# A change to a kernel

A Trainium2 kernel in raw Bass. Each change is traced through the code before it is run; then its result is given, and at the end why.

## The inputs

From the reference program:

~~~python
kernel_name = 'mk_xattn_seq_d2_seqx_r8_737aa5'
~~~

The reference program's inputs, by name, type and shape:

~~~text
x: float32 [16, 128, 256]
ctx_2048: float32 [16, 128, 256]
mask_Bx1xSxS2_ff0: float32 [16, 1, 128, 128]
L0_xattn_Wq: float32 [256, 256]
L0_xattn_bq: float32 [256]
L0_xattn_Wk: float32 [256, 64]
L0_xattn_bk: float32 [64]
L0_xattn_Wv: float32 [256, 64]
L0_xattn_bv: float32 [64]
L0_xattn_Wo: float32 [256, 256]
L0_xattn_bo: float32 [256]
L0_xattn_gamma: float32 [256]
L0_xattn_beta: float32 [256]
L1_xattn_Wq: float32 [256, 256]
L1_xattn_bq: float32 [256]
L1_xattn_Wk: float32 [256, 64]
L1_xattn_bk: float32 [64]
L1_xattn_Wv: float32 [256, 64]
L1_xattn_bv: float32 [64]
L1_xattn_Wo: float32 [256, 256]
L1_xattn_bo: float32 [256]
L1_xattn_gamma: float32 [256]
L1_xattn_beta: float32 [256]
~~~

## The kernel

This version passes the check below. Lines that stand in the diff are not repeated here, as marked.

~~~python
from contextlib import ExitStack
import concourse.bass as bass
import numpy as np
from concourse import mybir
F32 = mybir.dt.float32
BF16 = mybir.dt.bfloat16
I32 = mybir.dt.int32
ALU = mybir.AluOpType
ACT = mybir.ActivationFunctionType
AX = mybir.AxisListType
P = 128
LAYERS, BATCH, L, S, D = 2, 16, 128, 128, 256
HEADS, KV, HD = 32, 8, 8
GROUP = HEADS // KV
KT = D // P
UNITS = LAYERS * BATCH
PARTS = 3
TERM_ROWS = PARTS * PARTS * HD
STACK_ROWS = TERM_ROWS + PARTS
RING = 4
HALF = KV // 2
KVD = KV * HD
# ... lines 23 to 44 stand in the diff
        def sem(name):
            return ctx.enter_context(nc.semaphore(name))
        def sems(name, count):
            return [sem(f"{name}{n}") for n in range(count)]
# ... lines 49 to 63 stand in the diff
        awake = sb("awake", [P, 4 * P], BF16)
        qT = sb("qT", [P, 2, KT * L], F32)
        kT = sb("kT", [P, 2, S], F32)
        q_rest = sb("q_rest", [P, 2, KT * L], F32)
        k_rest = sb("k_rest", [P, 2, S], F32)
        q_parts = sb("q_parts", [P, 2, PARTS, KT * L], BF16)
        k_parts = sb("k_parts", [P, 2, PARTS, S], BF16)
# ... lines 71 to 82 stand in the diff
        z = sb("z", [P, D], F32)
        stats = sb("stats", [P, 6], F32)
        mean_var = sb("mean_var", [P, 2], F32)
        var_eps = sb("var_eps", [P, 1], F32)
        minus_half = sb("minus_half", [P, 1], F32)
        rstd = sb("rstd", [P, 1], F32)
# ... lines 89 to 118 stand in the diff
        max_rows_loaded = sems("max_rows_loaded", 2)
        y_left = sems("y_left", 2)
        awake_set = sem("awake_set")
        ident_step = sem("ident_step")
        consts_set = sem("consts_set")
# ... lines 124 to 152 stand in the diff
        ln_step = sem("ln_step")
        yT_ready = sem("yT_ready")
        yT_copied = sem("yT_copied")
        def split(engine, f, rest, parts, step, done):
            engine.tensor_tensor(rest, f, parts[0], ALU.subtract).then_inc(step, 1)
            engine.tensor_tensor(parts[1], f, parts[0], ALU.subtract).then_inc(step, 1)
            engine.wait_ge(step, done + 2)
            engine.tensor_tensor(parts[2], rest, parts[1], ALU.subtract).then_inc(step, 1)
        def split_qk(engine, u):
            two = u % 2
            need(engine, qk_read, reads_before(u) + 4)
            split(engine, qT[:, two], q_rest[:, two], [q_parts[:, two, n] for n in range(PARTS)],
                  q_split[two], PARTS * (u // 2))
            if u < BATCH:
# ... lines 167 to 186 stand in the diff
                sp.dma_start(q_scratch[u].rearrange("a p n -> p a n"), q_parts[:, two]).then_inc(q_stored[two], 16)
                if u < BATCH:
                    sp.wait_ge(k_split[two], PARTS * (u // 2 + 1))
                    for part in range(PARTS):
                        sp.dma_start(k_scratch[u, :, :, part].rearrange("a d (h s) -> (a d) h s", h=KV),
                                     k_parts[:, two, part]).then_inc(k_stored[two], 16)
            def load_stacks(u):
                layer, b = place(u)
                slot, two = u % RING, u % 2
                need(sp, scoresT_ready, KV * (u - RING + 1))
                if u < RING:
                    sp.wait_ge(k_padded, 1)
                sp.wait_ge(q_stored[two], 16 * (u // 2 + 1))
                sp.dma_start(q_stack[0:TERM_ROWS, slot].rearrange("p h l -> p (h l)"),
                             q_scratch[u].rearrange("a (d h) n -> (a d) (h n)", d=HD).unsqueeze(1)
                             .broadcast_to([PARTS * HD, PARTS, HEADS * L])).then_inc(stacks_loaded[slot], 16)
                if layer == 0:
                    sp.wait_ge(k_stored[two], 16 * PARTS * (u // 2 + 1))
                sp.dma_start(k_stack[0:TERM_ROWS, slot].rearrange("p h l -> p (h l)"),
                             k_scratch[b, layer].rearrange("d a n -> (d a) n").partition_broadcast(PARTS)
                             ).then_inc(stacks_loaded[slot], 16)
# ... lines 208 to 217 stand in the diff
            for t in range(-AHEAD, UNITS + 5):
                if live(t - 1):
                    load_max_rows(t - 1)
                if BATCH <= t - 4 < UNITS:
                    store_y(t - 4)
                if live(t + 2):
# ... lines 224 to 242 stand in the diff
                sp.wait_ge(k_stored[two], 16 * PARTS * BATCH // 2)
        @block.gpsimd
        def _(pool):
            nc.gpsimd.memset(awake[:], 0.0).then_inc(awake_set, 1)
            nc.gpsimd.memset(identf[:], 0.0).then_inc(ident_step, 1)
# ... lines 248 to 258 stand in the diff
                    pool.wait_ge(consts_set, 1)
                done = LN_STEPS * u
                pool.wait_ge(norm_step, NORM_STEPS * (u + 1))
                nc.gpsimd.tensor_tensor(rstd[:], var_eps[:], minus_half[:], ALU.pow).then_inc(ln_step, 1)
                pool.wait_ge(ln_step, done + 1)
                nc.gpsimd.tensor_scalar(normed[:], z[:], mean_var[:, 0:1], rstd[:, 0:1],
                                        ALU.subtract, ALU.mult).then_inc(ln_step, 1)
                pool.wait_ge(ln_step, done + 2)
                nc.gpsimd.tensor_tensor(scaled[:], normed[:], rows_sb[:, layer, D:2 * D], ALU.mult).then_inc(ln_step, 1)
                if layer == 1:
                    need(pool, y_left[u % 2], 16 * ((u - BATCH) // 2))
                pool.wait_ge(ln_step, done + 3)
                nc.gpsimd.tensor_tensor(x_sb[:, b] if layer == 0 else y[:, u % 2], scaled[:],
                                        rows_sb[:, layer, 2 * D:3 * D], ALU.add).then_inc(ln_step, 1)
            def add_bo(u):
                layer, b = place(u)
                if u == 0:
                    pool.wait_ge(rows_loaded, 16)
                if layer == 0 and b % X_GROUP == 0:
                    pool.wait_ge(x_loaded[b // X_GROUP], 16)
                if layer == 1:
                    pool.wait_ge(ln_step, LN_STEPS * (b + 1))
                need(pool, norm_step, NORM_STEPS * (u - 1) + 1)
                nc.gpsimd.tensor_tensor(x_bo[:], x_sb[:, b], rows_sb[:, layer, 0:D], ALU.add).then_inc(x_bo_ready, 1)
            for t in range(-AHEAD, UNITS + 5):
                if live(t - 4):
# ... lines 285 to 299 stand in the diff
                    return
                u, kv = g // KV, g % KV
# ... lines 302 to 370 stand in the diff
                if not live(u):
                    return
                dve.wait_ge(scores_ready, KV * u + kv + 1)
# ... lines 374 to 401 stand in the diff
                need(dve, ln_step, LN_STEPS * (u - 1) + 2)
                nc.vector.tensor_tensor(z[:], proj_ps, x_bo[:], ALU.add).then_inc(norm_step, 1)
                dve.wait_ge(norm_step, NORM_STEPS * u + 1)
                nc.vector.bn_stats(stats[:], z[:]).then_inc(norm_step, 1)
            def variance(u):
                dve.wait_ge(norm_step, NORM_STEPS * u + 2)
                nc.vector.bn_aggr(mean_var[:], stats[:]).then_inc(norm_step, 1)
# ... lines 409 to 465 stand in the diff
            def scoresT(g, masked):
                if not live(g // KV):
# ... lines 468 to 475 stand in the diff
                                      start=True, stop=not masked)
                if masked:
                    mm = nc.tensor.matmul(t_bank[kv % 2][:].rearrange("p (g l) -> p g l", g=GROUP),
# ... lines 479 to 555 stand in the diff
                for k in range(KT):
                    mm = nc.tensor.matmul(proj_ps, attnT[:, k], wo_sb[:, layer, k], start=(k == 0), stop=(k == KT - 1))
                mm.then_inc(proj_ready, 1)
# ... lines 559 to 611 stand in the diff
                for t in range(UNITS + 4):
                    phase(t, True)
            with pe.Else():
                for t in range(UNITS + 4):
                    phase(t, False)
def kernel(**inputs):
    import concourse.bacc as bacc
# ... lines 619 to 638 stand in the diff
    nc = bacc.Bacc("TRN2", target_bir_lowering=False, num_devices=1)
    arrays = {name: np.ascontiguousarray(a) for name, a in arrays.items()}
    args = [nc.dram_tensor(name, a.shape, mybir.dt.from_np(a.dtype), kind="ExternalInput").ap()
            for name, a in arrays.items()]
    result = nc.dram_tensor("result", (BATCH, L, D), F32, kind="ExternalOutput").ap()
    cross_attention(nc, *args, result)
    done = run_bass_kernel_spmd(nc, [arrays], core_ids=[0])
    return done.results[0]["result"]
~~~

## The check

Each version is built for the chip and then run in the instruction-level simulator with its race detector on. The run must end, and the outputs must be finite and agree with the reference within bounds. A version can fail by a data race, a semaphore race, a deadlock, NaN or inf, wrong values, a read of memory that it has not written, or a refusal by the build. The simulator fills memory that was never written with NaN and refuses most reads of bytes that still belong to an earlier tile. The race detector takes semaphore waits and drains, with what follows from them, as order. Queue order serves between TensorE's matmuls and transposes, except in the row-tile case below; on another engine it does not order a compute instruction's write after an earlier compute instruction's read, whatever the distance. It also counts as data races, when nothing orders them, two engines on one PSUM bank and 32-partition quadrant, reads included; two matmuls from different row tiles of one tiling mode into one bank and quadrant; and two Pool instructions in which different Q7 cores both read or both write the same 16 partitions, the cores being counted from each operand's start partition. A wait on an engine's compute instruction covers its earlier compute instructions. Most reads of SBUF or PSUM bytes last written under another tensor's name are refused, padding included.

## Change 1, to the kernel above

~~~diff
--- before.py
+++ after.py
@@ -23,22 +23,28 @@
 SCALE = float(HD) ** -0.5
 EPS = 1e-6
 TWO_ONES = float(np.array([0x3F803F80], np.uint32).view(np.float32)[0])
-LAG = 14
+LAG = 15
 AHEAD = 3
 V_AHEAD = 1
 X_GROUP = 4
-MAXT_STEPS, NORM_STEPS, LN_STEPS = 4, 4, 4
-STACK_DMAS, INPUT_DMAS = 2, 2
+S_BANKS = 3
+INPUT_GROUPS = ((0, 1), (1, 2), (2, 4), (4, 8), (8, 12), (12, 16))
+MAXT_STEPS, FLIP_STEPS, NORM_STEPS, LN_STEPS = 3, 4, 4, 4
+STACK_DMAS = 2
+LEAD = KT * D
+VW = 4 * HD
 def live(u):
     return 0 <= u < UNITS
 def place(u):
     return u // BATCH, u % BATCH
 def reads_before(u):
     return 6 * min(u, BATCH) + 4 * max(u - BATCH, 0)
+def input_group(b):
+    return next(n for n, (first, end) in enumerate(INPUT_GROUPS) if first <= b < end)
 def need(engine, sem, count):
     if count > 0:
         engine.wait_ge(sem, count)
-def cross_attention(nc, x, xT, ctxT, mask, w_q, w_kv, w_o, b_q, b_k, rows, out):
+def cross_attention(nc, x, inputs, mask, lead, w_q1, w_kv, w_o, rows, out):
     with ExitStack() as ctx:
         def sb(name, shape, dt):
             return ctx.enter_context(nc.sbuf_tensor(name, shape, dt))
@@ -49,15 +55,13 @@
         q_scratch = nc.dram_tensor("q_scratch", (UNITS, PARTS, P, KT * L), BF16).ap()
         k_scratch = nc.dram_tensor("k_scratch", (BATCH, LAYERS, HD, PARTS, KV * S), BF16).ap()
         x_sb = sb("x_sb", [P, BATCH, D], F32)
-        xT_sb = sb("xT_sb", [P, KT, BATCH, L], F32)
-        ctx_sb = sb("ctx_sb", [P, RING, KT, S], F32)
+        in_sb = sb("in_sb", [P, BATCH, 2, KT, L], F32)
         mask_sb = sb("mask_sb", [P, BATCH, S], F32)
-        wq_sb = sb("wq_sb", [P, LAYERS, KT, D], F32)
+        lead_sb = sb("lead_sb", [P, LEAD + LAYERS * KT + 1], F32)
+        wq1_sb = sb("wq1_sb", [P, LEAD], F32)
         wkv_sb = sb("wkv_sb", [P, KT, 2, LAYERS * KVD], F32)
         wo_sb = sb("wo_sb", [P, LAYERS, KT, D], F32)
-        bq_sb = sb("bq_sb", [P, LAYERS, KT], F32)
-        bq_scaled = sb("bq_scaled", [P, LAYERS, KT], F32)
-        bk_sb = sb("bk_sb", [LAYERS * KVD, 1], F32)
+        bq_scaled = sb("bq_scaled", [P, LAYERS * KT], F32)
         bv_sb = sb("bv_sb", [P, LAYERS, KVD], F32)
         rows_sb = sb("rows_sb", [P, LAYERS, 3 * D], F32)
         identf = sb("identf", [P, P], F32)
@@ -71,12 +75,12 @@
         q_stack = sb("q_stack", [P, RING, HEADS, L], BF16)
         k_stack = sb("k_stack", [P, RING, KV, S], BF16)
         row_max = sb("row_max", [P, 2, HEADS], F32)
-        max_parts = sb("max_parts", [HEADS, 2, PARTS, L], BF16)
-        v_ones = sb("v_ones", [P, RING, KV, 32], F32)
-        v_later = sb("v_later", [P, BATCH, KV, 32], F32)
+        max_parts = sb("max_parts", [PARTS * HEADS, 2, L], BF16)
+        v_ones = sb("v_ones", [P, RING, KV * VW + 2 * HD], F32)
+        v_later = sb("v_later", [P, BATCH, KV * VW + 2 * HD], F32)
         probs = sb("probs", [P, 2, KV, GROUP * L], F32)
-        oT_sb = sb("oT_sb", [P, 2, GROUP * L], F32)
-        recip = sb("recip", [P, 2, 16], F32)
+        o_sb = sb("o_sb", [P, 16 * VW], F32)
+        recip = sb("recip", [P, HEADS], F32)
         attn = sb("attn", [P, D], F32)
         attnT = sb("attnT", [P, KT, L], F32)
         x_bo = sb("x_bo", [P, D], F32)
@@ -89,30 +93,30 @@
         normed = sb("normed", [P, D], F32)
         scaled = sb("scaled", [P, D], F32)
         y = sb("y", [P, 2, D], F32)
-        mask_top = sb("mask_top", [P, 1], F32)
-        mask_any = sb("mask_any", [P, 1], F32)
-        mask_flag = sb("mask_flag", [P, 1], I32)
+        mask_sum = sb("mask_sum", [P, HEADS], F32)
+        mask_any = sb("mask_any", [1, 1], F32)
+        mask_flag = sb("mask_flag", [1, 1], I32)
         def bank(name):
             return ctx.enter_context(nc.psum_tensor(name, [P, 512], F32))
-        s_bank = [bank("s_bank0"), bank("s_bank1")]
+        s_bank = [bank(f"s_bank{n}") for n in range(S_BANKS)]
         t_bank = [bank("t_bank0"), bank("t_bank1")]
         oT_bank = bank("oT_bank")
-        o_bank = bank("o_bank")
-        qk_bank = bank("qk_bank")
+        qkv_bank = bank("qkv_bank")
         misc_bank = bank("misc_bank")
         maxT_ps = misc_bank[0:HEADS, 0:L]
         rest_ps = misc_bank[0:HEADS, L:2 * L]
-        v_ps = misc_bank[:, 2 * L:3 * L]
         proj_ps = misc_bank[:, 0:D]
-        wq_loaded = sems("wq_loaded", LAYERS)
+        def project_bank(u):
+            return t_bank[u - 1] if u in (1, 2) else qkv_bank
+        lead_loaded = sem("lead_loaded")
+        wq1_loaded = sem("wq1_loaded")
         wkv_loaded = sem("wkv_loaded")
-        biases_loaded = sem("biases_loaded")
         bv_loaded = sem("bv_loaded")
         rows_loaded = sem("rows_loaded")
         wo_loaded = sem("wo_loaded")
         masks_loaded = sem("masks_loaded")
         x_loaded = sems("x_loaded", BATCH // X_GROUP)
-        inputs_loaded = sems("inputs_loaded", RING)
+        inputs_loaded = sems("inputs_loaded", len(INPUT_GROUPS))
         stacks_loaded = sems("stacks_loaded", RING)
         q_stored = sems("q_stored", 2)
         k_stored = sems("k_stored", 2)
@@ -124,29 +128,26 @@
         k_padded = sem("k_padded")
         v_padded = sem("v_padded")
         v_later_padded = sem("v_later_padded")
+        sum_cleared = sem("sum_cleared")
         bias_scaled = sem("bias_scaled")
-        top_found = sem("top_found")
+        sum_found = sem("sum_found")
+        sumT_ready = sem("sumT_ready")
         any_found = sem("any_found")
         flag_ready = sem("flag_ready")
-        qk_projected = sem("qk_projected")
+        qkv_projected = sem("qkv_projected")
         qk_read = sem("qk_read")
         q_split = sems("q_split", 2)
         k_split = sems("k_split", 2)
-        v_projected = sem("v_projected")
         v_ready = sem("v_ready")
         scores_ready = sem("scores_ready")
         max_done = sem("max_done")
         maxT_ready = sem("maxT_ready")
+        max_high = sem("max_high")
         maxT_step = sem("maxT_step")
         scoresT_ready = sem("scoresT_ready")
         exp_done = sem("exp_done")
         oT_ready = sem("oT_ready")
-        oT_copied = sem("oT_copied")
-        o_ready = sem("o_ready")
-        recip_done = sem("recip_done")
-        o_normed = sem("o_normed")
-        attnT_ready = sem("attnT_ready")
-        attnT_copied = sem("attnT_copied")
+        flip_step = sem("flip_step")
         proj_ready = sem("proj_ready")
         x_bo_ready = sem("x_bo_ready")
         norm_step = sem("norm_step")
@@ -167,20 +168,20 @@
                 need(engine, qk_read, reads_before(u + 1))
                 split(engine, kT[:, two], k_rest[:, two], [k_parts[:, two, n] for n in range(PARTS)],
                       k_split[two], PARTS * (u // 2))
+        def blocks_of(v):
+            return v[:, :, 0:KV * VW].rearrange("p r (h c) -> p r h c", c=VW)
         block = ctx.enter_context(nc.Block())
-        xT_d = xT.rearrange("(k p) b l -> p k b l", p=P)
         rows_d = rows.rearrange("(a n) -> a n", a=LAYERS)
-        def load_inputs(engine, b):
-            for to, from_ in ((xT_sb[:, :, b], xT_d[:, :, b]),
-                              (ctx_sb[:, b % RING], ctxT[b].rearrange("(k p) s -> p k s", p=P))):
-                engine.dma_start(to, from_).then_inc(inputs_loaded[b % RING], 16)
+        def load_inputs(engine, group):
+            first, end = INPUT_GROUPS[group]
+            engine.dma_start(in_sb[:, first:end].rearrange("p b a k l -> p (b a k l)"),
+                             inputs[:, first:end].rearrange("p b a k l -> p (b a k l)")).then_inc(inputs_loaded[group], 16)
         @block.sync
         def _(sp):
-            sp.dma_start(wq_sb[:, 0], w_q[0].rearrange("(k p) n -> p k n", p=P)).then_inc(wq_loaded[0], 16)
-            sp.dma_start(wkv_sb[:].rearrange("p k a n -> p k (a n)"),
-                         w_kv.rearrange("(k p) n -> p k n", p=P)).then_inc(wkv_loaded, 16)
-            load_inputs(sp, 1)
-            sp.dma_start(mask_sb[:], mask.rearrange("b o l s -> l (b o) s")).then_inc(masks_loaded, 16)
+            sp.dma_start(lead_sb[:], lead).then_inc(lead_loaded, 16)
+            sp.dma_start(wkv_sb[:].rearrange("p k a n -> p (k a n)"), w_kv).then_inc(wkv_loaded, 16)
+            sp.dma_start(mask_sb[:].rearrange("p b s -> p (b s)"), mask).then_inc(masks_loaded, 16)
+            load_inputs(sp, 2)
             def store_parts(u):
                 two = u % 2
                 sp.wait_ge(q_split[two], PARTS * (u // 2 + 1))
@@ -208,10 +209,8 @@
             def load_max_rows(u):
                 slot, two = u % RING, u % 2
                 need(sp, scoresT_ready, KV * (u - RING + 1))
-                for part, step in enumerate((1, 3, 4)):
-                    sp.wait_ge(maxT_step, MAXT_STEPS * u + step)
-                    sp.dma_start(q_stack[TERM_ROWS + part:TERM_ROWS + part + 1, slot],
-                                 max_parts[:, two, part]).then_inc(max_rows_loaded[two], 16)
+                sp.wait_ge(maxT_step, MAXT_STEPS * (u + 1))
+                sp.dma_start(q_stack[TERM_ROWS:STACK_ROWS, slot], max_parts[:, two]).then_inc(max_rows_loaded[two], 16)
             def store_y(u):
                 sp.wait_ge(ln_step, LN_STEPS * (u + 1))
                 sp.dma_start(out[u - BATCH], y[:, u % 2]).then_inc(y_left[u % 2], 16)
@@ -224,19 +223,17 @@
                     load_stacks(t + 2)
                 if live(t + AHEAD):
                     store_parts(t + AHEAD)
-                b = t + 5
-                if 2 <= b < BATCH:
-                    need(sp, v_projected, b - RING + 1)
-                    load_inputs(sp, b)
-                if t == -1:
+                if t in (-2, 2, 6):
+                    load_inputs(sp, 3 + (t + 2) // 4)
+                if t == 0:
                     sp.dma_start(rows_sb[:], rows_d[:, 0:3 * D].partition_broadcast(P)).then_inc(rows_loaded, 16)
-                if t >= 0 and t % X_GROUP == 0 and t < BATCH:
-                    sp.dma_start(x_sb[:, t:t + X_GROUP],
-                                 x[t:t + X_GROUP].rearrange("b l d -> l b d")).then_inc(x_loaded[t // X_GROUP], 16)
+                if t > 0 and t % X_GROUP == 1 and t < BATCH:
+                    sp.dma_start(x_sb[:, t - 1:t - 1 + X_GROUP],
+                                 x[t - 1:t - 1 + X_GROUP].rearrange("b l d -> l b d")).then_inc(x_loaded[t // X_GROUP], 16)
                 if t == 1:
-                    sp.dma_start(wo_sb[:], w_o.rearrange("a (k p) n -> p a k n", p=P)).then_inc(wo_loaded, 16)
-                if t == 2:
-                    sp.dma_start(wq_sb[:, 1], w_q[1].rearrange("(k p) n -> p k n", p=P)).then_inc(wq_loaded[1], 16)
+                    sp.dma_start(wo_sb[:].rearrange("p a k n -> p (a k n)"), w_o).then_inc(wo_loaded, 16)
+                if t == 3:
+                    sp.dma_start(wq1_sb[:], w_q1).then_inc(wq1_loaded, 16)
             for two in range(2):
                 sp.wait_ge(y_left[two], 16 * BATCH // 2)
                 sp.wait_ge(q_stored[two], 16 * UNITS // 2)
@@ -248,11 +245,11 @@
             pool.wait_ge(ident_step, 1)
             nc.gpsimd.affine_select(out=identf[:], in_=identf[:], compare_op=ALU.not_equal, fill=1.0, base=0,
                                     pattern=[[-1, P]], channel_multiplier=1).then_inc(ident_step, 1)
+            nc.gpsimd.memset(mask_sum[:], 0.0).then_inc(sum_cleared, 1)
             nc.gpsimd.memset(minus_half[:], -0.5).then_inc(consts_set, 1)
-            nc.gpsimd.memset(v_later[:], 1.0).then_inc(v_later_padded, 1)
-            def flags():
-                pool.wait_ge(top_found, 1)
-                nc.gpsimd.partition_all_reduce(mask_any[:], mask_top[:], P, bass.bass_isa.ReduceOp.max).then_inc(any_found, 1)
+            nc.gpsimd.memset(v_later[:], 0.0).then_inc(v_later_padded, 1)
+            pool.wait_ge(v_later_padded, 1)
+            nc.gpsimd.memset(blocks_of(v_later)[:, :, :, 3 * HD:4 * HD], 1.0).then_inc(v_later_padded, 1)
             def layer_norm(u):
                 layer, b = place(u)
                 if u == 0:
@@ -285,15 +282,12 @@
                     layer_norm(t - 4)
                 if live(t - 3):
                     add_bo(t - 3)
-                if 0 < t + AHEAD < UNITS:
+                if 2 <= t + AHEAD < UNITS:
                     split_qk(pool, t + AHEAD)
-                if t == -2:
-                    flags()
         @block.scalar
         def _(act):
             load_inputs(act, 0)
-            act.dma_start(bq_sb[:], b_q).then_inc(biases_loaded, 16)
-            act.dma_start(bk_sb[:], b_k).then_inc(biases_loaded, 16)
+            load_inputs(act, 1)
             act.dma_start(bv_sb[:], rows_d[:, 3 * D:3 * D + KVD].partition_broadcast(P)).then_inc(bv_loaded, 16)
             def exp(g):
                 if not live(g // KV):
@@ -302,69 +296,73 @@
                 act.wait_ge(scoresT_ready, g + 1)
                 need(act, oT_ready, 2 * (u - 2) + kv // HALF + 1)
                 nc.scalar.activation(probs[:, u % 2, kv], t_bank[kv % 2][:], ACT.Exp).then_inc(exp_done, 1)
-            def copy_oT(u, half):
-                act.wait_ge(oT_ready, 2 * u + half + 1)
-                need(act, o_ready, 2 * (u - 1) + half + 1)
-                nc.scalar.activation(oT_sb[:, half], oT_bank[:], ACT.Copy).then_inc(oT_copied, 1)
             def read_q(u, k):
                 layer, two = u // BATCH, u % 2
                 if k == 0:
-                    act.wait_ge(qk_projected, u + 1)
+                    act.wait_ge(qkv_projected, u + 1)
                     need(act, q_split[two], PARTS * (u // 2))
                     need(act, q_stored[two], 16 * (u // 2))
                 for q in (qT[:, two, k * L:(k + 1) * L], q_parts[:, two, 0, k * L:(k + 1) * L]):
-                    nc.scalar.activation(q, qk_bank[:, k * L:(k + 1) * L], ACT.Identity,
-                                         bias=bq_scaled[:, layer, k:k + 1], scale=SCALE).then_inc(qk_read, 1)
+                    nc.scalar.activation(q, project_bank(u)[:, k * L:(k + 1) * L], ACT.Identity,
+                                         bias=bq_scaled[:, layer * KT + k:layer * KT + k + 1],
+                                         scale=SCALE).then_inc(qk_read, 1)
             def read_k(u):
                 two = u % 2
                 need(act, k_split[two], PARTS * (u // 2))
                 need(act, k_stored[two], 16 * PARTS * (u // 2))
                 for k in (kT[:, two], k_parts[:, two, 0]):
-                    nc.scalar.activation(k, qk_bank[:, D:D + S], ACT.Identity, bias=bk_sb[:, 0:1]).then_inc(qk_read, 1)
-            def copy_attnT(u):
-                act.wait_ge(attnT_ready, u + 1)
-                need(act, proj_ready, u)
-                nc.scalar.activation(attnT[:], o_bank[:, 0:D].rearrange("p (k l) -> p k l", k=KT),
-                                     ACT.Copy).then_inc(attnT_copied, 1)
+                    nc.scalar.activation(k, project_bank(u)[:, D:D + S], ACT.Identity,
+                                         bias=lead_sb[:, LEAD + LAYERS * KT:]).then_inc(qk_read, 1)
+            def max_first(u):
+                act.wait_ge(maxT_ready, u + 1)
+                need(act, max_rows_loaded[u % 2], 16 * (u // 2))
+                nc.scalar.activation(max_parts[0:HEADS, u % 2], maxT_ps, ACT.Copy).then_inc(max_high, 1)
             def copy_yT(b):
                 act.wait_ge(yT_ready, b + 1)
-                nc.scalar.activation(xT_sb[:, :, b], qk_bank[:, 0:KT * L].rearrange("p (k l) -> p k l", k=KT),
+                nc.scalar.activation(in_sb[:, b, 0].rearrange("p k l -> p (k l)"), qkv_bank[:, 0:KT * L],
                                      ACT.Copy).then_inc(yT_copied, 1)
-            act.wait_ge(biases_loaded, 32)
-            nc.scalar.activation(bq_scaled[:], bq_sb[:], ACT.Copy, scale=SCALE).then_inc(bias_scaled, 1)
+            def sum_mask():
+                act.wait_ge(masks_loaded, 16)
+                act.wait_ge(sum_cleared, 1)
+                nc.scalar.activation(probs[:, 0, 0:KV // 2].rearrange("p h n -> p (h n)"),
+                                     mask_sb[:].rearrange("p b s -> p (b s)"), ACT.Abs,
+                                     accum_out=mask_sum[:, 0:1]).then_inc(sum_found, 1)
+            act.wait_ge(lead_loaded, 16)
+            nc.scalar.activation(bq_scaled[:], lead_sb[:, LEAD:LEAD + LAYERS * KT], ACT.Copy,
+                                 scale=SCALE).then_inc(bias_scaled, 1)
             act.wait_ge(bias_scaled, 1)
             for t in range(-AHEAD, UNITS + 5):
                 g = KV * t - LAG
                 exp(g)
-                if live(t - 3):
-                    copy_oT(t - 3, 1)
                 exp(g + 1)
+                if live(t - 1):
+                    max_first(t - 1)
+                exp(g + 2)
                 if live(t + AHEAD):
                     read_q(t + AHEAD, 0)
-                exp(g + 2)
+                exp(g + 3)
                 if live(t + AHEAD):
                     read_q(t + AHEAD, 1)
+                exp(g + 4)
                 if t + AHEAD < BATCH:
                     read_k(t + AHEAD)
-                exp(g + 3)
-                exp(g + 4)
-                if live(t - 3):
-                    copy_attnT(t - 3)
+                if t == -AHEAD:
+                    sum_mask()
+                    act.wait_ge(sum_found, 1)
                 exp(g + 5)
-                if live(t - 2):
-                    copy_oT(t - 2, 0)
+                exp(g + 6)
+                exp(g + 7)
                 if 0 <= t - 4 < BATCH:
                     copy_yT(t - 4)
-                exp(g + 6)
-                exp(g + 7)
         @block.vector
         def _(dve):
             nc.vector.memset(k_stack[64:96].rearrange("p r h l -> p (r h l)").bitcast(F32), TWO_ONES).then_inc(k_padded, 1)
-            nc.vector.memset(v_ones[:], 1.0).then_inc(v_padded, 1)
-            def flags():
-                dve.wait_ge(masks_loaded, 16)
-                nc.vector.tensor_reduce(mask_top[:], mask_sb[:], AX.XY, ALU.max,
-                                        apply_absolute_value=True).then_inc(top_found, 1)
+            nc.vector.memset(v_ones[:], 0.0).then_inc(v_padded, 1)
+            dve.wait_ge(v_padded, 1)
+            nc.vector.memset(blocks_of(v_ones)[:, :, :, 3 * HD:4 * HD], 1.0).then_inc(v_padded, 1)
+            def flag():
+                dve.wait_ge(sumT_ready, 1)
+                nc.vector.tensor_reduce(mask_any[:], misc_bank[0:1, 0:P], AX.X, ALU.max).then_inc(any_found, 1)
                 dve.wait_ge(any_found, 1)
                 nc.vector.tensor_scalar(mask_flag[:], mask_any[:], 0.0, None, ALU.not_equal).then_inc(flag_ready, 1)
             def maximum(u, kv):
@@ -374,28 +372,35 @@
                 if kv == 0:
                     need(dve, maxT_ready, u - 1)
                 nc.vector.tensor_reduce(row_max[:, u % 2, GROUP * kv:GROUP * (kv + 1)],
-                                        s_bank[kv % 2][:].rearrange("p (g s) -> p g s", g=GROUP),
+                                        s_bank[(KV * u + kv) % S_BANKS][:].rearrange("p (g s) -> p g s", g=GROUP),
                                         AX.X, ALU.max, negate=True).then_inc(max_done, 1)
             def max_rows(u):
-                parts, done = max_parts[:, u % 2], MAXT_STEPS * u
-                dve.wait_ge(maxT_ready, u + 1)
-                need(dve, max_rows_loaded[u % 2], 16 * PARTS * (u // 2))
-                nc.vector.tensor_copy(parts[:, 0], maxT_ps).then_inc(maxT_step, 1)
-                dve.wait_ge(maxT_step, done + 1)
-                nc.vector.tensor_tensor(rest_ps, maxT_ps, parts[:, 0], ALU.subtract).then_inc(maxT_step, 1)
-                dve.wait_ge(maxT_step, done + 2)
-                nc.vector.tensor_copy(parts[:, 1], rest_ps).then_inc(maxT_step, 1)
-                dve.wait_ge(maxT_step, done + 3)
-                nc.vector.tensor_tensor(parts[:, 2], rest_ps, parts[:, 1], ALU.subtract).then_inc(maxT_step, 1)
-            def normalise(u, half):
-                o = o_bank[:].rearrange("p (n c) -> p n c", c=32)
-                dve.wait_ge(o_ready, 2 * u + half + 1)
-                nc.vector.reciprocal(recip[:, half], o[:, :, HD]).then_inc(recip_done, 1)
-                dve.wait_ge(recip_done, 2 * u + half + 1)
-                need(dve, attnT_ready, u)
-                nc.vector.tensor_tensor(attn[:, half * P:(half + 1) * P].rearrange("p (n c) -> p n c", c=HD),
-                                        o[:, :, 0:HD], recip[:, half].unsqueeze(2).broadcast_to([P, 16, HD]),
-                                        ALU.mult).then_inc(o_normed, 1)
+                high, mid, low = (max_parts[HEADS * n:HEADS * (n + 1), u % 2] for n in range(PARTS))
+                dve.wait_ge(max_high, u + 1)
+                nc.vector.tensor_tensor(mid, maxT_ps, high, ALU.subtract).then_inc(maxT_step, 1)
+                nc.vector.tensor_tensor(rest_ps, maxT_ps, high, ALU.subtract).then_inc(maxT_step, 1)
+                dve.wait_ge(maxT_step, MAXT_STEPS * u + 2)
+                nc.vector.tensor_tensor(low, rest_ps, mid, ALU.subtract).then_inc(maxT_step, 1)
+            def blocks(v):
+                return v.rearrange("p (b n c) -> p b n c", b=4, n=4)
+            def flip_o(u):
+                dve.wait_ge(oT_ready, 2 * (u + 1))
+                nc.vector.transpose(blocks(o_sb[:]), oT_bank[:].rearrange("p (n b l) -> p b n l", n=4, b=4)
+                                    ).then_inc(flip_step, 1)
+            def reciprocal(u):
+                dve.wait_ge(flip_step, FLIP_STEPS * u + 1)
+                o = o_sb[:].rearrange("p (n c) -> p n c", c=2 * HD)
+                nc.vector.reciprocal(recip[:], o[:, :, HD]).then_inc(flip_step, 1)
+            def normalise(u):
+                dve.wait_ge(flip_step, FLIP_STEPS * u + 2)
+                o = o_sb[:].rearrange("p (n c) -> p n c", c=2 * HD)
+                nc.vector.tensor_tensor(attn[:].rearrange("p (n d) -> p n d", d=HD), o[:, :, 0:HD],
+                                        recip[:].unsqueeze(2).broadcast_to([P, HEADS, HD]), ALU.mult).then_inc(flip_step, 1)
+            def flip_attn(u):
+                dve.wait_ge(flip_step, FLIP_STEPS * u + 3)
+                need(dve, proj_ready, u)
+                nc.vector.transpose(attnT[:].rearrange("p k (b l) -> p b k l", b=4),
+                                    attn[:].rearrange("p (b k c) -> p b k c", b=4, k=KT)).then_inc(flip_step, 1)
             def residual(u):
                 dve.wait_ge(proj_ready, u + 1)
                 dve.wait_ge(x_bo_ready, u + 1)
@@ -409,57 +414,66 @@
                 dve.wait_ge(norm_step, NORM_STEPS * u + 3)
                 nc.vector.tensor_scalar(var_eps[:], mean_var[:, 1:2], EPS, None, ALU.add).then_inc(norm_step, 1)
             def values(b):
+                v_ps = project_bank(b + 2)[:, D + S:D + 2 * S]
                 def heads(v):
                     return v.rearrange("p (h d) -> p h d", d=HD)
                 if b == 0:
                     dve.wait_ge(bv_loaded, 16)
-                    dve.wait_ge(v_padded, 1)
-                    dve.wait_ge(v_later_padded, 1)
-                dve.wait_ge(v_projected, b + 1)
+                    dve.wait_ge(v_padded, 2)
+                    dve.wait_ge(v_later_padded, 2)
+                dve.wait_ge(qkv_projected, b + 3)
                 need(dve, oT_ready, 2 * (b - RING + 1))
-                for layer, to in ((0, v_ones[:, b % RING, :, 0:HD]), (1, v_later[:, b, :, 0:HD])):
-                    nc.vector.tensor_tensor(to, heads(v_ps[:, layer * KVD:(layer + 1) * KVD]), heads(bv_sb[:, layer]),
+                for layer, to in ((0, v_ones[:, b % RING]), (1, v_later[:, b])):
+                    nc.vector.tensor_tensor(to[:, 2 * HD:].rearrange("p (h c) -> p h c", c=VW)[:, :, 0:HD],
+                                            heads(v_ps[:, layer * KVD:(layer + 1) * KVD]), heads(bv_sb[:, layer]),
                                             ALU.add).then_inc(v_ready, 1)
             for t in range(-AHEAD, UNITS + 5):
                 if t == -AHEAD:
                     split_qk(dve, 0)
-                    flags()
+                    flag()
+                if t == -AHEAD + 1:
+                    split_qk(dve, 1)
                 maximum(t, 0)
+                if live(t - 4):
+                    variance(t - 4)
+                maximum(t, 1)
+                if live(t - 3):
+                    flip_o(t - 3)
+                maximum(t, 2)
+                if live(t - 3):
+                    reciprocal(t - 3)
                 if live(t - 1):
                     max_rows(t - 1)
-                maximum(t, 1)
-                maximum(t, 2)
-                if live(t - 3):
-                    normalise(t - 3, 1)
                 maximum(t, 3)
+                if live(t - 3):
+                    normalise(t - 3)
                 maximum(t, 4)
+                if live(t - 3):
+                    flip_attn(t - 3)
                 if 0 <= t + V_AHEAD < BATCH:
                     values(t + V_AHEAD)
                 maximum(t, 5)
                 maximum(t, 6)
+                maximum(t, 7)
                 if live(t - 3):
                     residual(t - 3)
-                maximum(t, 7)
-                if live(t - 2):
-                    normalise(t - 2, 0)
-                if live(t - 3):
-                    variance(t - 3)
         @block.tensor
         def _(pe):
             def scores(u, kv, masked):
                 if not live(u):
                     return
                 layer, b = place(u)
-                slot = u % RING
+                slot, n = u % RING, KV * u + kv
+                to = s_bank[n % S_BANKS]
                 if kv == 0:
                     pe.wait_ge(stacks_loaded[slot], 16 * STACK_DMAS * (u // RING + 1))
-                need(pe, max_done, KV * u + kv - 1)
+                need(pe, max_done, n - S_BANKS + 1)
                 for g in range(GROUP):
-                    mm = nc.tensor.matmul(s_bank[kv % 2][:, g * S:(g + 1) * S],
+                    mm = nc.tensor.matmul(to[:, g * S:(g + 1) * S],
                                           q_stack[0:TERM_ROWS, slot, GROUP * kv + g], k_stack[0:TERM_ROWS, slot, kv],
                                           start=(g == 0), stop=(g == GROUP - 1 and not masked), skip_group_check=True)
                 if masked:
-                    mm = nc.tensor.matmul(s_bank[kv % 2][:].rearrange("p (g s) -> p g s", g=GROUP), identf[:],
+                    mm = nc.tensor.matmul(to[:].rearrange("p (g s) -> p g s", g=GROUP), identf[:],
                                           mask_sb[:, b:b + 1].broadcast_to([P, GROUP, S]),
                                           start=False, stop=True, skip_group_check=True)
                 mm.then_inc(scores_ready, 1)
@@ -468,8 +482,11 @@
                     return
                 u, kv = g // KV, g % KV
                 slot, two = u % RING, u % 2
+                if g == 0:
+                    pe.wait_ge(qk_read, reads_before(AHEAD))
+                    pe.wait_ge(v_ready, 2)
                 if kv == 0:
-                    pe.wait_ge(max_rows_loaded[two], 16 * PARTS * (u // 2 + 1))
+                    pe.wait_ge(max_rows_loaded[two], 16 * (u // 2 + 1))
                 need(pe, exp_done, g - 1)
                 mm = nc.tensor.matmul(t_bank[kv % 2][:], k_stack[0:STACK_ROWS, slot, kv],
                                       q_stack[0:STACK_ROWS, slot, GROUP * kv:GROUP * (kv + 1)],
@@ -479,77 +496,64 @@
                                           mask_sb[:, u % BATCH], identf[:].unsqueeze(1).broadcast_to([P, GROUP, L]),
                                           start=False, stop=True)
                 mm.then_inc(scoresT_ready, 1)
-            def project_qk(u):
+            def project(u):
                 layer, b = place(u)
+                to = project_bank(u)
                 if u == 0:
-                    pe.wait_ge(wq_loaded[0], 16)
+                    pe.wait_ge(lead_loaded, 16)
                 if u == BATCH:
-                    pe.wait_ge(wq_loaded[1], 16)
-                need(pe, qk_read, reads_before(u))
+                    pe.wait_ge(wq1_loaded, 16)
+                if u >= AHEAD:
+                    pe.wait_ge(qk_read, reads_before(u))
+                    need(pe, v_ready, 2 * min(u - 2, BATCH))
                 need(pe, yT_copied, min(u - AHEAD - 4, BATCH))
-                if layer == 0:
-                    pe.wait_ge(inputs_loaded[b % RING], 16 * INPUT_DMAS * (b // RING + 1))
+                if layer == 0 and b == INPUT_GROUPS[input_group(b)][0]:
+                    pe.wait_ge(inputs_loaded[input_group(b)], 16)
+                w = (lead_sb if layer == 0 else wq1_sb)[:, 0:LEAD].rearrange("p (k n) -> p k n", k=KT)
                 for n in range(KT):
                     for k in range(KT):
-                        mm = nc.tensor.matmul(qk_bank[:, n * L:(n + 1) * L], wq_sb[:, layer, k, n * P:(n + 1) * P],
-                                              xT_sb[:, k, b],
+                        mm = nc.tensor.matmul(to[:, n * L:(n + 1) * L], w[:, k, n * P:(n + 1) * P], in_sb[:, b, 0, k],
                                               start=(n == 0 and k == 0), stop=(k == KT - 1), skip_group_check=True)
+                if u == 0:
+                    pe.wait_ge(wkv_loaded, 16)
                 if layer == 0:
-                    if u == 0:
-                        pe.wait_ge(wkv_loaded, 16)
                     for k in range(KT):
-                        mm = nc.tensor.matmul(qk_bank[:, D:D + S], wkv_sb[:, k, 0], ctx_sb[:, b % RING, k],
+                        mm = nc.tensor.matmul(to[:, D:D + S], wkv_sb[:, k, 0], in_sb[:, b, 1, k],
                                               start=False, stop=(k == KT - 1), skip_group_check=True)
-                mm.then_inc(qk_projected, 1)
-            def project_v(b, t):
-                if live(t - 1):
-                    pe.wait_ge(maxT_step, MAXT_STEPS * t)
-                else:
-                    need(pe, v_ready, 2 * b)
-                for k in range(KT):
-                    mm = nc.tensor.matmul(v_ps, ctx_sb[:, b % RING, k], wkv_sb[:, k, 1],
-                                          start=(k == 0), stop=(k == KT - 1))
-                mm.then_inc(v_projected, 1)
+                if 0 <= u - 2 < BATCH:
+                    for k in range(KT):
+                        mm = nc.tensor.matmul(to[:, D + S:D + 2 * S], in_sb[:, u - 2, 1, k], wkv_sb[:, k, 1],
+                                              start=False, stop=(k == KT - 1), skip_group_check=True)
+                mm.then_inc(qkv_projected, 1)
             def transpose_max(u):
                 pe.wait_ge(max_done, KV * (u + 1))
                 if live(u - 3):
                     pe.wait_ge(norm_step, NORM_STEPS * (u - 3) + 1)
                 else:
-                    pe.wait_ge(v_ready, 2 * (u + 2))
+                    need(pe, maxT_step, MAXT_STEPS * u)
                 nc.tensor.transpose(maxT_ps, row_max[:, u % 2], identf[:]).then_inc(maxT_ready, 1)
             def probs_v(u, half):
                 layer, b = place(u)
                 pe.wait_ge(exp_done, KV * u + HALF * (half + 1))
-                need(pe, oT_copied, 2 * u + half)
                 if half == 0:
+                    need(pe, flip_step, FLIP_STEPS * (u - 1) + 1)
                     pe.wait_ge(v_ready, 2 * min(u + 1, BATCH))
-                for j in range(HALF):
-                    kv = half * HALF + j
-                    v = v_ones[:, b % RING, kv] if layer == 0 else v_later[:, b, kv]
-                    mm = nc.tensor.matmul(oT_bank[32 * j:32 * (j + 1)], v, probs[:, u % 2, kv], start=True, stop=True)
+                for odd in range(2):
+                    for j in range(HALF):
+                        kv = half * HALF + j
+                        first = kv * VW + 2 * HD * (1 - odd)
+                        v = v_ones[:, b % RING, first:first + VW] if layer == 0 else v_later[:, b, first:first + VW]
+                        mm = nc.tensor.matmul(
+                            oT_bank[32 * j:32 * (j + 1), half * 2 * L:(half + 1) * 2 * L].rearrange("p (a l) -> p a l", a=2), v,
+                            probs[:, u % 2, kv].rearrange("p (a c l) -> p c a l", a=2, c=2)[:, odd],
+                            start=(odd == 0), stop=(odd == 1), skip_group_check=True)
                 mm.then_inc(oT_ready, 1)
-            def transpose_o(u, half):
-                pe.wait_ge(oT_copied, 2 * u + half + 1)
-                if half == 1:
-                    pe.wait_ge(o_normed, 2 * u + 1)
-                else:
-                    need(pe, attnT_copied, u)
-                for g in range(GROUP):
-                    mm = nc.tensor.transpose(o_bank[:, g * P:(g + 1) * P], oT_sb[:, half, g * L:(g + 1) * L], identf[:])
-                mm.then_inc(o_ready, 1)
-            def transpose_attn(u):
-                pe.wait_ge(o_normed, 2 * (u + 1))
-                for k in range(KT):
-                    mm = nc.tensor.transpose(o_bank[:, k * L:(k + 1) * L], attn[:, k * P:(k + 1) * P], identf[:])
-                mm.then_inc(attnT_ready, 1)
             def project_out(u, t):
                 layer = u // BATCH
-                pe.wait_ge(attnT_copied, u + 1)
+                pe.wait_ge(flip_step, FLIP_STEPS * (u + 1))
                 if u == 0:
                     pe.wait_ge(wo_loaded, 16)
-                if t + V_AHEAD < BATCH:
-                    pe.wait_ge(v_ready, 2 * (t + V_AHEAD + 1))
-                elif live(t - 1):
+                if live(t - 1):
                     pe.wait_ge(maxT_step, MAXT_STEPS * t)
                 else:
                     need(pe, norm_step, NORM_STEPS * (u - 1) + 1)
@@ -559,53 +563,49 @@
             def transpose_y(b, t):
                 pe.wait_ge(ln_step, LN_STEPS * (b + 1))
                 need(pe, qk_read, reads_before(min(t + AHEAD + 1, UNITS)))
+                need(pe, v_ready, 2 * min(t + AHEAD - 1, BATCH))
                 for k in range(KT):
-                    mm = nc.tensor.transpose(qk_bank[:, k * L:(k + 1) * L], x_sb[:, b, k * P:(k + 1) * P], identf[:])
+                    mm = nc.tensor.transpose(qkv_bank[:, k * L:(k + 1) * L], x_sb[:, b, k * P:(k + 1) * P], identf[:])
                 mm.then_inc(yT_ready, 1)
             def phase(t, masked):
                 g = KV * t - LAG
                 scores(t, 0, masked)
                 scoresT(g, masked)
+                if live(t - 3):
+                    probs_v(t - 3, 1)
+                scores(t, 1, masked)
+                scoresT(g + 1, masked)
                 if live(t - 1):
                     transpose_max(t - 1)
-                if live(t + AHEAD):
-                    project_qk(t + AHEAD)
-                scores(t, 1, masked)
-                scoresT(g + 1, masked)
-                if live(t - 3):
-                    transpose_o(t - 3, 1)
                 scores(t, 2, masked)
                 scoresT(g + 2, masked)
+                if live(t + AHEAD):
+                    project(t + AHEAD)
                 scores(t, 3, masked)
                 scoresT(g + 3, masked)
-                if 0 <= t + V_AHEAD < BATCH:
-                    project_v(t + V_AHEAD, t)
-                if live(t - 3):
-                    transpose_attn(t - 3)
                 scores(t, 4, masked)
                 scoresT(g + 4, masked)
                 if live(t - 2):
                     probs_v(t - 2, 0)
+                scores(t, 5, masked)
+                scoresT(g + 5, masked)
+                scores(t, 6, masked)
+                scoresT(g + 6, masked)
+                if live(t - 3):
+                    project_out(t - 3, t)
+                scores(t, 7, masked)
+                scoresT(g + 7, masked)
                 if 0 <= t - 4 < BATCH:
                     transpose_y(t - 4, t)
-                scores(t, 5, masked)
-                scoresT(g + 5, masked)
-                if live(t - 3):
-                    project_out(t - 3, t)
-                scores(t, 6, masked)
-                scoresT(g + 6, masked)
-                if live(t - 2):
-                    transpose_o(t - 2, 0)
-                scores(t, 7, masked)
-                scoresT(g + 7, masked)
-                if live(t - 2):
-                    probs_v(t - 2, 1)
             pe.wait_ge(awake_set, 1)
-            for n in range(8):
+            for n in range(9):
                 nc.tensor.matmul(s_bank[n % 2][:], awake[:, 0:P], awake[:], start=True, stop=True)
+            project(0)
+            project(1)
             pe.wait_ge(ident_step, 2)
-            for t in range(-AHEAD, 0):
-                phase(t, False)
+            pe.wait_ge(sum_found, 1)
+            nc.tensor.transpose(misc_bank[0:HEADS, 0:P], mask_sum[:], identf[:]).then_inc(sumT_ready, 1)
+            project(2)
             pe.wait_ge(flag_ready, 1)
             any_mask = pe.value_load(mask_flag[0:1, 0:1])
             with pe.If(any_mask):
@@ -619,20 +619,23 @@
     from concourse.bass_utils import run_bass_kernel_spmd
     def both(name):
         return [np.asarray(inputs[f"L{n}_xattn_{name}"]) for n in range(LAYERS)]
+    def by_partition(w):
+        return w.reshape(KT, P, -1).transpose(1, 0, 2).reshape(P, -1)
     q_order = np.arange(D).reshape(HEADS // 2, 2, HD).transpose(1, 2, 0).reshape(-1)
     k_order = np.arange(KVD).reshape(KV, HD).T.reshape(-1)
-    o_order = np.arange(D).reshape(2, HALF, GROUP, HD).transpose(0, 2, 1, 3).reshape(-1)
     x, context = np.asarray(inputs["x"]), np.asarray(inputs["ctx_2048"])
+    w_q = [by_partition(w[:, q_order]) for w in both("Wq")]
+    b_q = [b[q_order].reshape(KT, P).T for b in both("bq")]
+    b_k = np.concatenate([b[k_order] for b in both("bk")])[:, None]
+    transposed = np.stack([x, context]).transpose(3, 1, 0, 2).reshape(KT, P, BATCH, 2, L)
     arrays = {
         "x": x,
-        "xT": x.transpose(2, 0, 1),
-        "ctxT": context.transpose(0, 2, 1),
-        "mask": np.asarray(inputs["mask_Bx1xSxS2_ff0"]),
-        "w_q": np.stack([w[:, q_order] for w in both("Wq")]),
-        "w_kv": np.concatenate([w[:, k_order] for w in both("Wk")] + both("Wv"), axis=1),
-        "w_o": np.stack([w[o_order] for w in both("Wo")]),
-        "b_q": np.stack([b[q_order].reshape(KT, P) for b in both("bq")]).transpose(2, 0, 1),
-        "b_k": np.concatenate([b[k_order] for b in both("bk")])[:, None],
+        "inputs": transposed.transpose(1, 2, 3, 0, 4),
+        "mask": np.asarray(inputs["mask_Bx1xSxS2_ff0"])[:, 0].transpose(1, 0, 2).reshape(L, BATCH * S),
+        "lead": np.concatenate([w_q[0], *b_q, b_k], axis=1),
+        "w_q1": w_q[1],
+        "w_kv": by_partition(np.concatenate([w[:, k_order] for w in both("Wk")] + both("Wv"), axis=1)),
+        "w_o": np.concatenate([by_partition(w) for w in both("Wo")], axis=1),
         "rows": np.stack([np.concatenate(r) for r in zip(both("bo"), both("gamma"), both("beta"), both("bv"))]),
     }
     arrays["rows"] = arrays["rows"].reshape(-1)
~~~

### Trace

1. The diff, in order.
- Constants: LAG 15, S_BANKS 3, MAXT_STEPS 3, FLIP_STEPS 4, VW 32, input groups.
- SBUF: `in_sb` replaces `xT_sb`/`ctx_sb`; `lead_sb` packs wq0, bq and bk; `v_ones`/`v_later` rows become 272 wide; `max_parts` becomes [96,2,128]; `o_sb` and `recip` are new shapes.
- PSUM: three `s_bank`, two `t_bank`, `oT_bank`, `qkv_bank`, `misc_bank`. `v_ps` leaves `misc_bank` for `project_bank(u)`.
- Semaphores: `qkv_projected`, `flip_step`, `max_high`, `sum_found`, `sumT_ready`; several removed.
- SP: one max-row DMA per unit, grouped inputs. Pool: padding memsets, no flags.
- ACT: `max_first`, `sum_mask`, reads of `project_bank(u)`.
- DVE: 32x32 transposes, `values` from `project_bank(b + 2)`.
- PE: `project` computes q, k and v in one bank; `probs_v` uses shifted weights.
- Host: arrays repacked, `o_order` dropped.

2. PSUM space: 3+2+1+1+1 = 8 banks of 2 KiB, exactly the eight banks present. `qkv_bank` holds q in 0:256, k in 256:384, v in 384:512, so one bank exactly. The first matmul starts the group; the k and v matmuls use `start=False` on cleared columns and overwrite on their first k. The Trainium skill's PSUM page supports that use of one clear for disjoint columns. At u=16 and 17 the k part is absent but v of b=14 and 15 is still made. This closes.

3. Value blocks. Ones sit at columns 24..31 of each 32 block, v at 16..23, zeros elsewhere. `first = kv * VW + 2 * HD * (1 - odd)`: odd=0 gives v, ones, 16 zeros; odd=1 gives 16 zeros, v, ones. The last slice is 240:272, within 272. Each column tile j has its own quadrant; `start=(odd == 0)` clears that quadrant's bits and odd=1 adds. Half 1 clears bits only, leaving half 0's data. Columns are half*256 + a*128 + l. This closes.

4. Does the layout reach natural head order? `flip_o` puts oT row 32j+c, column n*128+b*32+l into o_sb partition 32j+l, column b*128+n*32+c. Denominators are at c=8 of each 16, as `o[:, :, HD]` reads. `flip_attn` gives attnT partition 32j+16a+8odd+d for k=half, which is feature 128*half+32j+8g+d. That is natural order, so dropping `o_order` is consistent.

5. Reuse of `o_sb`. `flip_o(u)` waits only `oT_ready` 2(u+1). Could `normalise(u-1)` still be reading? `project_out(u-1)` in phase u+2 waits `flip_step` 4u, and `probs_v(u, 1)` follows it on PE in phase u+3 before the increment. `normalise(u)` waits 4u+2, covering `flip_attn(u-1)`. `attnT` waits `proj_ready` u. All closed.

6. Max rows. ACT writes `high` (partitions 0:32) after `max_rows_loaded` 16*(u//2), the count reached by unit u-2. DVE waits `max_high` u+1, then writes 32:64 and later 64:96. The operands `rest_ps` (PSUM, partition 0) and `mid` (SBUF, partition 32) are not two SBUF inputs. The DMA from 96x128 to 3x4096 has equal counts and the same element order; the Trainium skill does not say that a leading count of 96 against 3 is refused. In `misc_bank`, PE, ACT and DVE form a chain `maxT_ready`, `max_high`, `maxT_step`, and `transpose_max(u)` waits `norm_step` 4(u-3)+1 for the residual read. Closed.

7. Scores. Bank n%3 is rewritten after `max_done` n-2, which includes n-3's maximum. scoresT's first use of `t_bank`, at g=0, waits `qk_read` 18 and `v_ready` 2, the reads of units 0 to 2 and of v for b=0. `exp` at g=8u+3 falls at index 2 of phase u+2, ahead of `probs_v(u, 0)`; g=8u+7 falls at index 6, ahead of `probs_v(u, 1)` in phase u+3. No cycle appears.

8. Mask sum. `probs[:, 0, 0:4]` has 2048 elements, as has the mask. `mask_sum` is cleared first (`sum_cleared`), ACT waits `sum_found`, and PE waits it before the transpose. DVE reads `misc_bank` after `sumT_ready`, and PE waits `flag_ready` before reusing the bank. Closed.

9. Who reads the bank of `project(u)`? ACT reads q and k: `act.wait_ge(qkv_projected, u + 1)`, then four q activations and two k activations. DVE reads v in `values(u-2)`: `dve.wait_ge(qkv_projected, b + 3)`, the same count u+1. Does either engine wait for the other? Take u=2, bank `t_bank[1]`, partitions 0:128. ACT's six reads are `qk_read` 13..18, in iteration t=-1. DVE runs `values(0)` in iteration t=-1. Its earlier waits are `qk_read` up to reads_before(1)+4 = 10 in `split_qk(dve, 1)`, plus padding, bias and `qkv_projected` 3. `need(dve, oT_ready, -6)` is empty. None reaches 13.

10. Is the order the other way? ACT at u=2 waits `qkv_projected` 3, `q_split[0]` 3, `q_stored[0]` 16, `k_split[0]` 3 and `k_stored[0]` 48. The split and store counts follow from unit 0's split and stores, and `qkv_projected` 3 from `project(2)`; none follows from `v_ready` 1 or 2. PE's waits before `project(2)` are `sum_found` and `ident_step`, which precede both readers. So no path exists in either direction.

11. A middle trip: t=5, u=8, b=6, bank `qkv_bank`. DVE passes `maximum(5, 4)`, which needs scores (5,4). PE reaches it after scoresT(g+3), needing `exp_done` g+2, that is exp(g+1) on ACT. ACT issues `read_q(8, 0)` only after exp(g+2). The `flip_attn(2)` wait on `proj_ready` adds nothing about unit 8. ACT's split and store waits concern unit 6 and older, and its other waits reach no `v_ready` past 12. Again unordered. PE's own next write waits on both `qk_read` and `v_ready`, which orders PE against each reader, not the readers against one another.

12. Disjoint columns (0:384 against 384:512) do not help. The Trainium skill's PSUM page says two engines touching one bank and quadrant at the same time collide even on reads and even on disjoint columns, and the check counts this as a data race when nothing orders them. Previously `v_ps` was in `misc_bank` and ACT read `qk_bank`, so this pairing is new.

13. Weighing: layouts, counts and ring reuse close. The unordered ACT and DVE reads of one bank occur from u=2 on and repeat through u=17. A build refusal of the new transposes or of the reshaped DMA is possible but no line supports it. The forecast is a data race by PSUM bank conflict, first at `values(0)` against `read_q(2, ...)`/`read_k(2)` in `t_bank[1]`.

Verdict before the run: it fails with a data race (chance of passing: 9 in 100).

### Result

The version failed with a data race.

~~~text
PsumBankConflict: PSUM bank conflict (core 0): DVE READ(t_bank1) and the earlier Activation READ(t_bank1) both use PSUM bank 4, partitions 0-31, and nothing orders them: the earlier instruction is Activation instruction #21 and engine DVE is only synchronized with Activation instructions through #17.
Prior Instruction I-1088 : ACT Activation out=[dt.bfloat16@q_parts_set+128:[[1536, 128], [1, 128]]] in=[dt.float32@t_bank1_set+128:[[512, 128], [1, 128]], dt.float32@bq_scaled_set+1:[[4, 128], [1, 1]], 0.3535533905932738, 0] func=ActivationFunctionType.Identity  update:S[qk_read]++1
Current Instruction I-2260 : DVE TensorTensor wait:S[qkv_projected]>=3 out=[dt.float32@v_ones_set+16:[[1088, 128], [32, 8], [1, 8]]] in=[dt.float32@t_bank1_set+384:[[512, 128], [1, 64]], dt.float32@bv_sb_set:[[128, 128], [1, 64]]] op=AluOpType.add  update:S[v_ready]++1
~~~

## Trying a fix

Steps 9 to 12 found it: `values(0)`, DVE `I-2260`, reads `t_bank1` with only `qkv_projected` >= 3 behind it. ACT `I-1088`, #21, is `read_q(2, 1)`'s second read, `qk_read` 16; #17 is count 12, waited in `split_qk(dve, 1)`. `values` must wait for unit b + 2's reads.

~~~diff
--- before.py
+++ after.py
@@ -423,4 +423,5 @@
                     dve.wait_ge(v_later_padded, 2)
                 dve.wait_ge(qkv_projected, b + 3)
+                dve.wait_ge(qk_read, reads_before(b + 3))
                 need(dve, oT_ready, 2 * (b - RING + 1))
                 for layer, to in ((0, v_ones[:, b % RING]), (1, v_later[:, b])):
~~~

The count is 18 for b = 0 and 104 for b = 15, exactly ACT's reads through unit b + 2. Those in iteration t follow `exp(g + 4)` at most, which needs `scores(t, 4)` and so `maximum(t, 1)`; `values` follows `maximum(t, 4)`, so no cycle closes. PE already waits for `v_ready` before the next write. The remaining risk is a fault hidden behind this one, as in the 32x32 transposes or the reshaped max-row DMA. Chance of passing: 83 in 100.

The patched version passed the check.

The run confirms that ordering `values(b)` after ACT's reads of unit b + 2 removes the conflict and closes no cycle; the patched version was not run on a chip. It cures the fault. The added wait also covers the kept `qkv_projected` wait, which becomes redundant. DVE gives up copying v, and the work queued behind it, while ACT still reads q and k of that unit. The shared q, k and v bank stays.

## Why change 1 failed

The deciding rule is in the check's text and on the Trainium skill's PSUM page: two engines on one bank and quadrant conflict when nothing orders them, reads included, and disjoint columns do not help. Before the change, bank placement protected these lines: DVE read `v_ps` in `misc_bank`, which ACT did not read, while ACT read `qk_bank`.

A chip would be harmed when the reads overlap: the page reports `PSUM_COLLISION` and wrong data for ScalarE and VectorE reads. Not run on a chip.

The trace in hindsight. Steps 9 and 10 decided it, with the right bank, engines and unit; step 12 supplied the rule. Step 9 has a false count: "`qk_read` up to reads_before(1)+4 = 10 in `split_qk(dve, 1)`". The same call then waits `need(engine, qk_read, reads_before(u + 1))`, which is 12 for u = 1, so "None reaches 13" stays true. The lists of waits in steps 9 and 10 are also incomplete: step 9 leaves out `sumT_ready` in `flag()`, which reaches ACT only through `sum_mask`, ahead of unit 1's reads, and step 10 leaves out PE's waits on `awake_set` and on the loads. None of these orders the two readers. Step 11's middle trip recounts correctly: `exp_done` g+2 reaches only exp(g+1), before `read_q(8, 0)`. That the first run got as far as the race report settles that the build accepts the new transposes and the 96-to-3 row DMA, doubts left in steps 6 and 13. The trace named no second fault, and the pass of the patched version showed none in the simulator.

To carry over. When outputs that different engines read are merged into one PSUM bank on the same 32-partition quadrant, check that the readers are ordered against each other, as well as the writer against each reader; one shared ready count does not order the readers against each other.
